# A change to a kernel

A Trainium2 kernel in raw Bass. Each change is traced through the code before it is run; then its result is given, and at the end why.

## The inputs

From the reference program:

~~~python
kernel_name = 'mk_adaln_d1_jaxref_r2_58bae6'
_drawn_inputs = setup_inputs
def setup_inputs(seed: int=0):
    np.random.seed(seed)
    _w = jnp.asarray
    def _L0_attn_setup():
        import jax, jax.numpy as jnp
        import numpy as np
        B, T, D, H = (4, 512, 512, 16)
        key = jax.random.key(seed)
        ks = jax.random.split(key, 7)
        x = jax.random.normal(ks[0], (B, T, D), dtype=jnp.float32)
        scale = 0.02
        Wq = jax.random.normal(ks[1], (D, D), dtype=jnp.float32) * scale
        Wk = jax.random.normal(ks[2], (D, D), dtype=jnp.float32) * scale
        Wv = jax.random.normal(ks[3], (D, D), dtype=jnp.float32) * scale
        bq = jax.random.normal(ks[4], (D,), dtype=jnp.float32) * scale
        bk = jax.random.normal(ks[5], (D,), dtype=jnp.float32) * scale
        bv = jax.random.normal(ks[6], (D,), dtype=jnp.float32) * scale
        temperature = jnp.ones((H, 1, 1), dtype=jnp.float32)
        return {'x': x, 'Wq': Wq, 'bq': bq, 'Wk': Wk, 'bk': bk, 'Wv': Wv, 'bv': bv, 'temperature': temperature}
    _L0_attn_in = _L0_attn_setup()
    def _L0_ffn_setup():
        import jax, jax.numpy as jnp
        import numpy as np
        CAPACITY_FACTOR = 0.5
        key = jax.random.key(seed)
        ks = jax.random.split(key, 5)
        B, S, D, F = (4, 2048, 512, 2048)
        scale_in = 1.0 / np.sqrt(D)
        scale_ff = 1.0 / np.sqrt(F)
        return {'hidden_states': jax.random.normal(ks[0], (B, S, D), dtype=jnp.float32), 'w_router': jax.random.normal(ks[1], (D,), dtype=jnp.float32) * scale_in, 'W1': jax.random.normal(ks[2], (D, F), dtype=jnp.float32) * scale_in, 'b1': jnp.zeros((F,), dtype=jnp.float32), 'W2': jax.random.normal(ks[3], (F, D), dtype=jnp.float32) * scale_ff, 'b2': jnp.zeros((D,), dtype=jnp.float32)}
    _L0_ffn_in = _L0_ffn_setup()
    _L0_c = _w((lambda *s: np.random.randn(*s).astype(np.float32) * 0.05)(8, 512))
    _L0_wmod = _w((lambda *s: np.random.randn(*s).astype(np.float32) * 0.05)(512, 6 * 512) * 512 ** (-0.5))
    _d = {'L0_attn_x': _L0_attn_in['x'], 'L0_attn_Wq': _L0_attn_in['Wq'], 'L0_attn_bq': _L0_attn_in['bq'], 'L0_attn_Wk': _L0_attn_in['Wk'], 'L0_attn_bk': _L0_attn_in['bk'], 'L0_attn_Wv': _L0_attn_in['Wv'], 'L0_attn_bv': _L0_attn_in['bv'], 'L0_attn_temperature': _L0_attn_in['temperature'], 'L0_ffn_w_router': _L0_ffn_in['w_router'], 'L0_ffn_W1': _L0_ffn_in['W1'], 'L0_ffn_b1': _L0_ffn_in['b1'], 'L0_ffn_W2': _L0_ffn_in['W2'], 'L0_ffn_b2': _L0_ffn_in['b2'], 'L0_c': _L0_c, 'L0_wmod': _L0_wmod}
    _x0 = _d['L0_attn_x']
    _d['L0_attn_x'] = jax.random.normal(jax.random.fold_in(jax.random.key(seed), 1), (8, 1024, 512), dtype=_x0.dtype)
    del _x0
    return _d
def setup_inputs(seed=0):
    import zlib
    import numpy as np
    out = dict(_drawn_inputs(seed))
    spreads = {'L0_attn_temperature': (1.0, 0.6), 'L0_ffn_b1': (0.0, 0.8), 'L0_ffn_b2': (0.0, 0.711)}
    factors = {'L0_attn_Wq': 6.634,
     'L0_attn_bq': 8.0,
     'L0_attn_Wk': 7.442,
     'L0_attn_bk': 8.0,
     'L0_attn_Wv': 7.631,
     'L0_attn_bv': 8.0}
    for name, (base, spread) in spreads.items():
        noise = np.random.default_rng([zlib.crc32(name.encode()), seed]).standard_normal(out[name].shape)
        drawn = base * np.exp(spread * noise) if base else spread * noise
        out[name] = jnp.asarray(drawn.astype(out[name].dtype))
    for name, factor in factors.items():
        out[name] = (out[name] * factor).astype(out[name].dtype)
    return out
~~~

## The kernel

This version passes the check below. Parts that the changes do not touch are left out, as marked.

~~~python
from contextlib import ExitStack
import concourse.bass as bass
from concourse import mybir
P = 128
B, T, D = 8, 1024, 512
H = 16
DH = D // H
F = 2048
KEEP = T // 2
CC = D // P
FC = F // P
HG = P // DH
TG = HG * DH * 2
SUBS = 2
PAIRS = SUBS * (T // P)
GB = T // TG
NG = B * GB
NQ = T // P
# ... lines 19 to 24 left out
TB = T // P
# ... lines 26 to 33 left out
AHEAD = 2 * SUBS
class Ranks:
    def __init__(self, nc, ctx):
# ... lines 37 to 40 left out
        self.scores = sb("scores", [P, AHEAD + 2 * NG])
        self.srow = sb("srow", [P, T])
        self.s8 = sb("s8", [P, TB])
        self.earlier = sb("earlier", [P, P], BF16)
        self.tok_i = sb("tok_i", [P, B * TB], I32)
        self.e_neg = sb("e_neg", [P, B * TB])
        self.tokens = sb("tokens", [P, B * TB, 2])
        self.tok8 = sb("tok8", [P, TB, 2])
        self.cmp_out = sb("cmp_out", [P, T], BF16)
        self.tie_out = sb("tie_out", [P, P], BF16)
        self.before = sb("before", [P, TB])
        self.above = sb("above", [P, TB])
        self.ties = sb("ties", [P, TB])
        self.rank = sb("rank", [P, TB])
        self.drop = sb("drop", [P, TB])
        self.first = sb("first", [P, 1])
        self.slot = sb("slot", [P, TB], I32)
# ... lines 58 to 61 left out
        self.s_slot = sem("s_slot")
        self.s_sel = sem("s_sel")
COUNTS = 3 * TB - 1
RANK_STEPS = 4
def count_before(nc, dve, r, t, count):
    own = t * P
    if t >= 1:
        dve.wait_ge(r.s_cmp, count(COUNTS, 3 * t - 2))
        nc.vector.tensor_scalar(r.cmp_out[:, 0:own], r.srow[:, 0:own], r.s8[:, t:t + 1], 0.0, ALU.is_ge, ALU.add,
                                accum_out=r.before[:, t:t + 1]).then_inc(r.s_cmp, 1)
def count_above(nc, dve, r, t, count):
    own = t * P
    nc.vector.tensor_scalar(r.cmp_out[:, own:T], r.srow[:, own:T], r.s8[:, t:t + 1], 0.0, ALU.is_gt, ALU.add,
                            accum_out=r.above[:, t:t + 1]).then_inc(r.s_cmp, 1)
    if t >= 1:
        dve.wait_ge(r.s_cmp, count(COUNTS, 3 * t - 1))
    nc.vector.scalar_tensor_tensor(out=r.tie_out[:], in0=r.srow[:, own:own + P], scalar=r.s8[:, t:t + 1],
                                   in1=r.earlier[:], op0=ALU.is_equal, op1=ALU.mult,
                                   accum_out=r.ties[:, t:t + 1]).then_inc(r.s_cmp, 1)
def find_slots(nc, dve, r, tokens_b, count):
    dve.wait_ge(r.s_cmp, count(COUNTS, COUNTS))
    nc.vector.tensor_tensor(r.rank[:], r.above[:], r.ties[:], ALU.add).then_inc(r.s_rank, 1)
    dve.wait_ge(r.s_rank, count(RANK_STEPS, 1))
    nc.vector.tensor_tensor(r.rank[:], r.rank[:], r.before[:], ALU.add).then_inc(r.s_rank, 1)
    dve.wait_ge(r.s_rank, count(RANK_STEPS, 2))
    nc.vector.tensor_scalar(r.drop[:], r.rank[:], float(KEEP), BIG, ALU.is_ge, ALU.mult).then_inc(r.s_rank, 1)
    dve.wait_ge(r.s_rank, count(RANK_STEPS, 3))
    nc.vector.tensor_copy(r.tok8[:], tokens_b)
    nc.vector.scalar_tensor_tensor(out=r.slot[:], in0=r.rank[:], scalar=r.first[:, 0:1], in1=r.drop[:],
                                   op0=ALU.add, op1=ALU.add).then_inc(r.s_slot, 1)
    nc.vector.tensor_scalar(r.first[:], r.first[:], float(KEEP), None, ALU.add).then_inc(r.s_rank, 1)
    dve.wait_ge(r.s_rank, count(RANK_STEPS, 4))
def store_kept(nc, r, sel_rows, tiles):
    for t in tiles:
        nc.gpsimd.indirect_dma_start(sel_rows, bass.IndirectOffsetOnAxis(r.slot[:, t:t + 1], 0), r.tok8[:, t, :], None,
                                     bounds_check=B * KEEP - 1, oob_is_err=False).then_inc(r.s_sel, 16)
def block_phases(nc, x, w_qkv, b_qkv, temperature, w_router, w_ffn, c, w_mod, out, h_rows, mod_rows, sel_rows, score_rows, r):
# ... lines 99 to 102 left out
    out_rows = out.rearrange("b t d -> (b t) d")
    sel_b = sel_rows.rearrange("(b k s) w -> b s k w", b=B, s=P)
    x_g = x.rearrange("b (g s h d t) c -> (b g) h t d s c", g=GB, s=SUBS, h=2, t=2)
    out_g = out.rearrange("b (g s h d t) c -> (b g) h t d s c", g=GB, s=SUBS, h=2, t=2)
    h_g = h_rows.rearrange("(n s h d t) c -> n h t d s c", n=NG, s=SUBS, h=2, t=2)
    with ExitStack() as ctx:
# ... lines 109 to 116 left out
        room2 = sb("room2", [P, 2 * FC * D], F16)
        room3 = sb("room3", [P, 2, CC, D], F32)
        assert 3 * W_LEN + 2 * H_LEN == 2 * CC * F and S_LEN + 4 * KV_LEN == 2 * FC * D
# ... lines 120 to 133 left out
        xt = [room3[:, (i + 1) // 2, 2 * ((i + 1) % 2):2 * ((i + 1) % 2) + 2, :] for i in range(3)] + [sb("xt3", [P, SUBS, D], F32)]
        xhat = room3[:, 0, 0:2, :]
        stats1 = sb("stats1", [P, SUBS, 6], F32)
        mv1 = sb("mv1", [P, SUBS, 2], F32)
        var1 = sb("var1", [P, SUBS], F32)
        nmean1 = sb("nmean1", [P, SUBS], F32)
        rstd1 = sb("rstd1", [P, SUBS], F32)
# ... lines 141 to 147 left out
        probs = sb("probs", [P, PROBS, T], F32)
# ... lines 149 to 151 left out
        x2 = [sb(f"x2_{i}", [P, SUBS, D], F32) for i in range(2)]
        stats2 = sb("stats2", [P, SUBS, 6], F32)
        mv2 = sb("mv2", [P, SUBS, 2], F32)
        var2 = sb("var2", [P, SUBS], F32)
        nmean2 = sb("nmean2", [P, SUBS], F32)
        rstd2 = sb("rstd2", [P, SUBS], F32)
        hbuf = sb("hbuf", [P, 2, SUBS, D], F32)
        base = sb("base", [P, 2, SUBS, D], F32)
# ... lines 160 to 171 left out
        w2_16 = room2[:].rearrange("p (z f n) -> p z f n", z=2, f=FC)
        stage = room3
        b1_col = sb("b1_col", [P, FC], F32)
# ... lines 175 to 233 left out
        s_stk = [[[sem(f"s_stk{k}{i}{s}") for s in range(SUBS)] for i in range(2)] for k in range(2)]
# ... lines 235 to 248 left out
        s_sc = sem("s_sc")
        s_exps = sem("s_exps")
        s_tok = sem("s_tok")
# ... lines 252 to 278 left out
        pv_done = sem("pv_done")
        acc_free = sem("acc_free")
# ... lines 281 to 286 left out
        s_xh2 = sem("s_xh2")
        s_hm = sem("s_hm")
        post_done = sem("post_done")
# ... lines 290 to 300 left out
        def ring_at(p, h2):
            u = 2 * p + h2
            return u + (u >= T_AT)
        def freed(b, g, v):
            return b * (GB * RING) + (g * RING + v + 1)
        def unit_no(b, g, u):
            return b * (GB * UNITS) + (g * UNITS + u + 1)
        def pair_no(b, g, p):
            return b * (GB * PAIRS) + (g * PAIRS + p + 1)
        def slot(g, v):
            return sc[:, (g * RING + v) % SLOTS, :]
        assert GB * RING % SLOTS == 0 and GB * UNITS % PROBS == 0
        ALL_PAIRS = NG * PAIRS + LAG
# ... lines 314 to 319 stand in the diff
            return n * per + off
        def only(per, off):
            return off
        first_ps = sc[:, 0, 0:D // 2]
        first_t = sc[:, 0, D:D + 2 * P]
        late_ps = sc[:, 1, 0:D]
        kv_first = [pj[:], sc[:, 1, D:2 * D], sc[:, 0, 0:D], acc[:]]
        q_first = [pj[:], sc[:, 1, D:2 * D]]
        @block.sync
        def _(sp):
            for i in range(2):
                sp.sem_inc(s_st[i], 16)
            def load_x(i, n):
# ... lines 333 to 361 left out
            def store_rows(n, par):
                for h2 in range(2):
                    for t in range(2):
                        at = DH * (2 * h2 + t)
                        sp.dma_start(h_g[n, h2, t], hbuf[at:at + DH, par]).then_inc(s_st[par], 16)
                        sp.dma_start(out_g[n, h2, t], base[at:at + DH, par]).then_inc(s_st[par], 16)
# ... lines 368 to 380 left out
            def store_scores(k):
                with nc.allow_non_contiguous_dma(reason="4 byte scores, a few thousand in all"):
                    sp.dma_start(score_rows[k].rearrange("(t p) -> p t", p=P), scores[:, bass.ds(k * TB + AHEAD, TB)]).then_inc(s_sc, 16)
            def load_scores(bat):
                sp.dma_start(r.srow[:], score_rows[bat].partition_broadcast(P)).then_inc(r.s_srow, 16)
            def load_kept(n):
                with nc.allow_non_contiguous_dma(reason="number and weight of 512 tokens"):
                    sp.wait_ge(r.s_sel, 16 * TB * (n + 1))
                    sp.dma_start(kept[:, n % 2], sel_b[n]).then_inc(s_kept[n % 2], 16)
            def load_weights(j):
                k = j // 2
                if j % 2 == 0:
                    src = W1[:, k * D:(k + 1) * D].rearrange("(c p) n -> p c n", p=P)
                else:
                    src = W2[k * 4 * P:(k + 1) * 4 * P, :].rearrange("(k p) n -> p k n", p=P)
                if j >= 2:
                    sp.wait_ge(w_lo, j - 1)
                sp.dma_start(stage[:, j % 2], src).then_inc(s_stage[j], 16)
            def body(b, last):
                ahead = [number(b * GB + g + 3 if g + 3 < GB else ((b + 1) % B) * GB + (g + 3) % GB) for g in range(GB)]
                before = [number(b * GB + g - 1 if g >= 1 else ((b + B - 1) % B) * GB + GB - 1) for g in range(GB)]
                batch_before = number((b + B - 1) % B)
                for g in range(GB):
# ... lines 404 to 416 stand in the diff
                    sp.wait_ge(x2_done, b * GB + g + 1)
                    if not (last and g >= GB - 3):
                        load_x((g + 3) % 4, ahead[g])
                    if last and g == GB - 1:
                        load_weights(1)
# ... lines 422 to 430 stand in the diff
                    if g == 1:
                        store_scores(batch_before)
            for b in range(B - 1):
                body(b, False)
            body(LAST, True)
            load_weights(3)
            sp.wait_ge(pv_done, ALL_PAIRS)
            sp.dma_start(b2_row, b2.partition_broadcast(P)).then_inc(s_b, 16)
# ... lines 439 to 454 stand in the diff
                    if n >= 1:
                        sp.wait_ge(s_gbb2, n)
                    sp.dma_start(gb_row[:, (n + 1) % 2], mod_rows[n + 1, 3].partition_broadcast(P)).then_inc(s_gb[(n + 1) % 2], 16)
            for i in range(2):
                sp.wait_ge(s_st[i], 128 * (NG // 2 + i) + 16)
                sp.wait_ge(s_out[i], 16 * KT * B // 2)
        def stk_count(b, g):
            return b * (128 * GB // 2) + 128 * (g // 2 + 1)
        @block.tensor
        def _(pe):
            def scores_of(b, g, p, h2):
                v = ring_at(p, h2)
# ... lines 467 to 495 left out
            def transposes(dst):
                for cc in range(CC):
                    for s in range(SUBS):
                        mm = nc.tensor.transpose(dst[:, (cc * SUBS + s) * P:(cc * SUBS + s + 1) * P],
# ... lines 500 to 544 left out
            for s in range(SUBS):
# ... lines 546 to 567 left out
            def body(b, last):
                for g in range(GB):
                    n4 = b * (GB * 4) + 4 * (g + 1)
                    n2 = b * (GB * 2) + 2 * (g + 1)
                    nxt = (g + 1) % 2
                    end = last and g == GB - 1
                    for p in range(PAIRS):
# ... lines 575 to 579 left out
                        if p in (LAG, LAG + NQ):
                            pe.wait_ge(acc_free, b * (GB * SUBS) + g * SUBS + (p - LAG) // NQ + 2)
                        products((p - LAG) % PAIRS).then_inc(pv_done, 1)
                        scores_of(b, g, p, 1)
                        if end:
                            if p in KEPT_AT:
                                cc = KEPT_AT.index(p)
                                if cc == 0:
                                    pe.wait_ge(q_evac, 2 * NG)
# ... lines 589 to 591 left out
                        elif p < 12:
                            if p % 3 == 0:
# ... lines 594 to 596 left out
                                else:
                                    pe.wait_ge(kv_evac, n4 + p // 3)
                                piece = kv_slice(nxt, p // 3)
                                next(piece)
                            elif p % 3 == 1:
# ... lines 602 to 604 left out
                        elif p % 2 == 0:
                            if p == 12:
                                pe.wait_ge(kv_evac, n4 + 4)
                            else:
                                pe.wait_ge(q_evac, n2 + 1)
                            piece = q_slice(nxt, (p - 12) // 2)
# ... lines 611 to 613 left out
                        if 2 * p + 2 == T_AT and not (last and g >= GB - 2):
# ... lines 615 to 619 left out
            body(LAST, True)
# ... lines 621 to 623 left out
            def ff1(n, f):
                if n == 0 and f == 0:
                    pe.wait_ge(slot_free, ALL_FREED)
                if n or f >= 2:
                    pe.wait_ge(gelu_done, nth(n, FC, f - 1))
# ... lines 629 to 637 left out
            def ff2_of(n, f, kts=range(KT)):
                if n == 0 and f % 4 == 0:
                    pe.wait_ge(w_lo, 2 * (f // 4) + 2)
                pe.wait_ge(g_split, nth(n, FC, f + 1))
                for kt in kts:
                    if n and f == 0:
                        pe.wait_ge(acc_out, nth(n - 1, KT, kt + 1))
                    for t, (a, z) in enumerate(((0, 0), (0, 1), (1, 0))):
                        mm = nc.tensor.matmul(ff2[kt], g16[:, nth(n, FC, f) % 3, a, kt * P:(kt + 1) * P], w2_16[:, z, f, :],
                                              start=(f == 0 and t == 0), stop=(f == FC - 1 and t == 2))
                    if f == FC - 1:
                        mm.then_inc(ff2_pe, 1)
            for n in ORDER:
                for f in range(FC):
# ... lines 652 to 654 left out
                    elif n:
                        ff2_of(n - 1, FC - 2 + f)
                    cc = f - KEPT_FROM[n > 0]
                    if n + 1 < B and 0 <= cc < CC:
                        if n == 0 and cc == 1:
                            pe.wait_ge(acc_free, 2 * NG + 1)
# ... lines 661 to 663 left out
            for kt in range(KT):
                ff2_of(B - 1, FC - 2, [kt])
                ff2_of(B - 1, FC - 1, [kt])
        @block.scalar
        def _(act):
# ... lines 669 to 676 left out
            for hq in range(HG):
                part = slice(DH * hq, DH * (hq + 1))
# ... lines 679 to 741 left out
            def body(b, last):
                for g in range(GB):
                    n4 = b * (GB * 4) + 4 * (g + 1)
                    n2 = b * (GB * 2) + 2 * (g + 1)
                    end = last and g == GB - 1
                    for p in range(PAIRS):
                        exp_unit(b, g, p, 0)
                        if p < 12 and p % 3 == 2 and not end:
                            evac_kv((g + 1) % GB, p // 3, n4 + p // 3 + 1, n4 + p // 3 - 1)
                        if (p == 13 or p == 15) and not end:
                            evac_q((g + 1) % 2, (p - 13) // 2, n2 + (p - 13) // 2 + 1)
                        if last and g == 1 and p == 2:
                            act.wait_ge(s_dot, 2 * (NG - 3) + 1)
                            nc.scalar.activation(r.e_neg[:, 0:LAST * TB], scores[:, AHEAD:AHEAD + LAST * TB], ACT.Exp, scale=-1.0).then_inc(s_exps, 1)
                        if end and p == 3:
                            for k in range(2):
                                for s in range(SUBS):
                                    act.wait_ge(s_stk[k][1][s], stk_count(LAST, GB - 1))
                            high_part(0)
                        if end and p == 11:
                            high_part(1)
                        if end and p - 1 in KEPT_AT:
                            kept_high(0, KEPT_AT.index(p - 1), aux[0])
                        no_entry = last and g >= GB - 2
# ... lines 766 to 774 left out
            body(LAST, True)
            high_part(2)
            act.wait_ge(s_d, 1)
            nc.scalar.activation(warm2[:], warm2[:], ACT.Gelu_apprx_tanh)
            act.wait_ge(s_b, 16)
            HIGH_AT = {2: 3, 4: 4, 6: 5, 7: 6, 9: 7}
            for n in ORDER:
                for f in range(FC):
                    q = nth(n, FC, f)
                    if q >= 2:
                        act.wait_ge(g_split, q - 1)
                    act.wait_ge(ff1_pe, q + 1)
                    nc.scalar.activation(g32[:, f % 2, :], ff[f % 2], ACT.Gelu_apprx_tanh, bias=b1_col[:, f:f + 1],
# ... lines 788 to 794 stand in the diff
                    if n + 1 < B and 0 <= cc < CC:
                        kept_high(n + 1, cc, aux[cc % 2])
        @block.vector
        def _(dve):
            nc.vector.memset(warm[:], 0.0).then_inc(s_const, 1)
            nc.vector.memset(minus_half[:], -0.5).then_inc(s_const, 1)
            nc.vector.memset(warm2[:], 0.0).then_inc(s_d, 1)
            nc.vector.memset(r.before[:, 0:1], 0.0)
            nc.vector.memset(r.first[:], 0.0)
            nc.vector.memset(cT[:], 0.0)
            nc.vector.memset(one_row[:], 0.0).then_inc(s_one, 1)
            dve.wait_ge(s_one, 1)
            nc.vector.memset(one_row[2 * DH:3 * DH], 1.0).then_inc(s_one, 1)
# ... lines 808 to 817 left out
            def wait_alone(s, count):
                dve.wait_ge(s, count)
                dve.sem_inc(s_idle, 1)
# ... lines 821 to 823 left out
            def aggregate(count):
                wait_alone(s_bn1, count * 2)
                for s in range(SUBS):
                    st = nc.vector.bn_aggr(mv1[:, s, :], stats1[:, s, :])
                st.then_inc(s_agg1, 1)
            for s in range(SUBS):
# ... lines 830 to 833 left out
            for m, add in ((1, 1.0), (0, 0.0)):
                now = mod_now[:, (1 - m) * CC:(2 - m) * CC].rearrange("p (h k) -> p h k", h=2)
                last = nc.vector.tensor_scalar(now, cols[:, m, :, :, 0], add, None, ALU.add)
            last.then_inc(s_now, 1)
            for m, add in ((1, 1.0), (0, 0.0)):
                part = slice((1 - m) * CC, (2 - m) * CC)
                after = mod_table[:, B, part].rearrange("p (h k) -> p h k", h=2)
                nc.vector.tensor_scalar(after, cols[:, m, :, :, B - 1], add, None, ALU.add)
                for h in range(2):
                    table = mod_table[:, 0:B, (1 - m) * CC + 2 * h:(1 - m) * CC + 2 * h + 2].rearrange("p b k -> p k b")
                    last = nc.vector.tensor_scalar(table, cols[:, m, h, :, 0:B], add, None, ALU.add)
            last.then_inc(s_table, 1)
# ... lines 846 to 854 left out
            for g in range(GB):
                last = nc.vector.tensor_scalar(k_bias[:, g, :], bk_stage, temp_col[:, g:g + 1], None, ALU.mult)
            last.then_inc(s_bias, 1)
            dve.wait_ge(s_xhat, 1)
            for s in range(SUBS):
# ... lines 860 to 896 left out
            def dot_router(s, b, g):
                nc.vector.scalar_tensor_tensor(out=dot_out[:, s], in0=hbuf[:, (g + 1) % 2, s, :], scalar=1.0, in1=router_row[:],
                                               op0=ALU.mult, op1=ALU.mult,
                                               accum_out=scores[:, bass.ds(b * (2 * GB) + 2 * g + s + SUBS, 1)]).then_inc(s_dot, 1)
# ... lines 901 to 905 left out
            def stats_of_x2(b, g, s):
                dve.wait_ge(x2_done, b * GB + g + 1)
                nc.vector.bn_stats(stats2[:, s, :], x2[(g + 1) % 2][:, s, :]).then_inc(s_bn2, 1)
            def aggregate2(b, g):
                wait_alone(s_bn2, b * (2 * GB) + 2 * (g + 1))
                for s in range(SUBS):
                    st = nc.vector.bn_aggr(mv2[:, s, :], stats2[:, s, :])
                st.then_inc(s_agg2, 1)
# ... lines 914 to 927 left out
            for s in range(SUBS):
# ... lines 929 to 932 left out
            nc.vector.tensor_copy(r.tokens[:, :, 0], r.tok_i[:]).then_inc(s_tok, 1)
            def weights(part, count):
                dve.wait_ge(s_exps, count)
                nc.vector.tensor_scalar(r.e_neg[:, part], r.e_neg[:, part], 1.0, None, ALU.add).then_inc(s_tok, 1)
                dve.wait_ge(s_tok, 2 * count)
                nc.vector.reciprocal(r.tokens[:, part, 1], r.e_neg[:, part]).then_inc(s_tok, 1)
            def low_part(j):
                k = j // 2
                dve.wait_ge(w_hi, j + 1)
                if j % 2 == 0:
                    hi, lo = (w1_16[:, z, :, k * D:(k + 1) * D] for z in range(2))
                else:
                    hi, lo = (w2_16[:, z, 4 * k:4 * (k + 1), :] for z in range(2))
                nc.vector.scalar_tensor_tensor(out=lo, in0=stage[:, j % 2], scalar=WS, in1=hi, op0=ALU.mult,
                                               op1=ALU.subtract).then_inc(w_lo, 1)
            def numbers(n):
                dve.wait_ge(s_kept[n % 2], 16 * (n // 2 + 1))
                nc.vector.tensor_copy(kept_i[:, n % 2], kept[:, n % 2, :, 0]).then_inc(s_ids, 1)
# ... lines 951 to 986 stand in the diff
                        if p == 3:
                            gated(b, g - 1, 1)
                        if p == 11:
                            gated(b, g, 0)
                        row_max(b, g, p, 1)
                        if p % 2 == 0:
# ... lines 993 to 1001 stand in the diff
                                dve.wait_ge(s_xhat, b * GB + g + 3)
# ... lines 1003 to 1013 stand in the diff
                            kept_low(0, CC - 1, aux[0])
            for b in range(B - 1):
                body(b, False)
            body(LAST, True)
# ... lines 1018 to 1024 stand in the diff
                if t == 0:
                    nc.vector.tensor_copy(r.s8[:], scores[:, n * TB + AHEAD:(n + 1) * TB + AHEAD]).then_inc(s_s8, 1)
                    dve.wait_ge(s_s8, n + 1)
                    dve.wait_ge(r.s_srow, 16 * (n + 1))
                count_before(nc, dve, r, t, count)
                count_above(nc, dve, r, t, count)
                if t == TB - 1:
                    find_slots(nc, dve, r, r.tokens[:, n * TB:(n + 1) * TB, :], count)
            def update_parts(n):
                par = n % 2
                if n == 0:
                    for i in range(2):
                        dve.wait_ge(s_st[i], 128 * (NG // 2 + i) + 16)
# ... lines 1038 to 1060 left out
            for n in ORDER:
                for f in range(FC):
                    q = nth(n, FC, f)
                    dve.wait_ge(gelu_done, q + 1)
                    nc.vector.tensor_copy(g16[:, q % 3, 0, :], g32[:, f % 2, :]).then_inc(g_hi, 1)
                    dve.wait_ge(g_hi, q + 1)
                    nc.vector.tensor_tensor(g16[:, q % 3, 1, :], g32[:, f % 2, :], g16[:, q % 3, 0, :], ALU.subtract).then_inc(g_split, 1)
                    if n and f == 1:
                        for kt in range(KT):
                            update_scaled(n - 1, kt)
                        for kt in range(KT):
                            update_added(n - 1, kt)
                    if n == 0:
                        if f in LOW_AT and f <= 2:
# ... lines 1075 to 1093 stand in the diff
                            for t in (2 * f - 4, 2 * f - 3):
                                count_tile(n + 1, t)
                        if f == 9:
                            numbers(n + 1)
                    cc = f - KEPT_FROM[n > 0]
                    if n + 1 < B and 0 <= cc < CC:
                        kept_low(n + 1, cc, aux[cc % 2])
                    if f == (FC - 1 if n + 1 < B else TB):
                        update_parts(n)
            for kt in range(KT):
                update_scaled(B - 1, kt)
                update_added(B - 1, kt)
        @block.gpsimd
        def _(pool):
# ... lines 1108 to 1115 left out
            for j in range(P // DH):
                h2, t = j // 2, j % 2
                rows_j = slice(DH * j, DH * (j + 1))
                nc.gpsimd.iota(r.tok_i[rows_j], pattern=[[P, B * TB]], base=2 * DH * h2 + t, channel_multiplier=2)
                part = r.earlier[rows_j].rearrange("q (h t d) -> q h t d", h=2, t=2)
                last = nc.gpsimd.affine_select(out=part, in_=part, compare_op=ALU.is_gt, fill=0.0, base=2 * DH * h2 + t,
                                               pattern=[[-2 * DH, 2], [-1, 2], [-2, DH]], channel_multiplier=2)
            last.then_inc(r.s_const, 1)
# ... lines 1124 to 1127 left out
            def wait_alone(s, count):
                pool.wait_ge(s, count)
                pool.sem_inc(s_idle, 1)
            def normed(dst, src, mv, var, nmean, rstd, s_agg, s_var, s_r, s_out, count):
# ... lines 1132 to 1137 left out
                for s in range(SUBS):
                    last = nc.gpsimd.tensor_scalar(dst[:, s, :], src[:, s, :], nmean[:, s:s + 1], rstd[:, s:s + 1], ALU.add, ALU.mult)
                last.then_inc(s_out, 1)
# ... lines 1141 to 1145 left out
            def split_kv(g, kk, count, own):
                dst = (k16, v16)[kk // 2][:, :, (kk % 2) * D:(kk % 2 + 1) * D]
                row = k_bias[:, g, :] if kk < 2 else v_bias[:]
                pool.wait_ge(kv_evac, count)
                nc.gpsimd.tensor_tensor(kv32[kk % 2][:], kv32[kk % 2][:], row, ALU.add).then_inc(kv_bias, 1)
                wait_alone(kv_bias, own)
                nc.gpsimd.tensor_scalar(dst[:, 0], kv32[kk % 2][:], 1.0, 1.0, ALU.mult, ALU.mult).then_inc(kv_hi, 1)
                pool.wait_ge(kv_hi, own)
                nc.gpsimd.tensor_tensor(dst[:, 1], kv32[kk % 2][:], dst[:, 0], ALU.subtract).then_inc(kv_split, 1)
# ... lines 1155 to 1166 left out
            for kk in range(2):
                split_kv(0, kk, kk + 1, kk + 1)
# ... lines 1169 to 1171 left out
            def residual(b, g):
                x2_b = x2[(g + 1) % 2]
                pool.wait_ge(acc_free, b * (GB * SUBS) + g * SUBS + 2)
                nc.gpsimd.tensor_tensor(x2_b[:], x2_b[:], xt[(g + 3) % 4][:], ALU.add).then_inc(x2_done, 1)
            def normed_before(b, g):
                par = (g + 1) % 2
                pool.wait_ge(s_st[par], b * (128 * GB // 2) + 128 * (g // 2) + 16)
                normed(hbuf[:, par], x2[par], mv2, var2, nmean2, rstd2, s_agg2, s_var2, s_r2, s_xh2, b * GB + g + 1)
            def times_row(dst, a, row, op, done):
                nc.gpsimd.tensor_tensor(dst, a, rows[:, row:row + 1, :].broadcast_to([P, SUBS, D]), op).then_inc(s_hm, 1)
                pool.wait_ge(s_hm, done)
            def h_times(b, g):
                h = hbuf[:, (g + 1) % 2]
                if g == 1:
                    pool.wait_ge(s_rows, b * 48 + 48)
                pool.wait_ge(s_xh2, b * GB + g + 1)
                times_row(h, h, 1, ALU.mult, b * (3 * GB) + 3 * g + 1)
            def h_plus(b, g):
                h = hbuf[:, (g + 1) % 2]
                times_row(h, h, 2, ALU.add, b * (3 * GB) + 3 * g + 2)
            def base_times(b, g):
                par = (g + 1) % 2
                times_row(base[:, par], hbuf[:, par], 3, ALU.mult, b * (3 * GB) + 3 * g + 3)
            def base_plus(b, g):
                par = (g + 1) % 2
                nc.gpsimd.tensor_tensor(base[:, par], base[:, par], x2[par][:], ALU.add).then_inc(post_done, 1)
            def behind_qn(b, g, j):
                wait_alone(qn_done, b * (GB * PAIRS // 2) + g * (PAIRS // 2) + j + 2)
# ... lines 1200 to 1202 left out
            def gather_h(n, src):
                par = n % 2
                wait_alone(s_ids, n + 1)
                for kt in range(KT):
                    nc.gpsimd.indirect_dma_start(hs[par][:, kt, :], None, src,
                                                 bass.IndirectOffsetOnAxis(kept_i[:, par, kt:kt + 1], 0)).then_inc(s_gh[par], 16)
            def gather_base(par, src):
                for kt in range(KT):
                    nc.gpsimd.indirect_dma_start(bs[par][:, kt, :], None, src,
                                                 bass.IndirectOffsetOnAxis(kept_i[:, par, kt:kt + 1], 0)).then_inc(s_gbs[par], 16)
            def body(b, last):
                for g in range(GB):
                    n4 = b * (GB * 4) + 4 * (g + 1)
                    n3 = b * GB + g + 3
                    nxt = (g + 1) % GB
                    prep = not (last and g >= GB - 2)
                    end = last and g == GB - 1
                    behind_qn(b, g, 0)
# ... lines 1221 to 1271 stand in the diff
                    nc.gpsimd.indirect_dma_start(out_rows, bass.IndirectOffsetOnAxis(kept_i[:, n % 2, kt:kt + 1], 0),
                                                 y[n % 2][:, kt, :], None).then_inc(s_out[n % 2], 16)
            for n in ORDER:
# ... lines 1275 to 1289 stand in the diff
    mod_rows = nc.dram_tensor("mod_rows", (B, 4, D), F32, kind="Internal").ap()
    sel_rows = nc.dram_tensor("sel_rows", (B * KEEP, 2), F32, kind="Internal").ap()
    score_rows = nc.dram_tensor("score_rows", (B, T), F32, kind="Internal").ap()
    with ExitStack() as ctx:
        r = Ranks(nc, ctx)
        block_phases(nc, x, (Wq, Wk, Wv), (bq, bk, bv), temperature, w_router, (W1, b1, W2, b2), c, wmod, out, h_rows, mod_rows,
                     sel_rows, score_rows, r)
_INS = ['L0_attn_x', 'L0_attn_Wq', 'L0_attn_bq', 'L0_attn_Wk', 'L0_attn_bk', 'L0_attn_Wv', 'L0_attn_bv', 'L0_attn_temperature',
        'L0_ffn_w_router', 'L0_ffn_W1', 'L0_ffn_b1', 'L0_ffn_W2', 'L0_ffn_b2', 'L0_c', 'L0_wmod']
def kernel(**inputs):
    import numpy as _np
    import concourse.bacc as _bacc
    from concourse import mybir as _mybir
# ... lines 1303 to 1309 left out
    args.append(nc.dram_tensor("out_0", (B, T, D), F32, kind="ExternalOutput").ap())
# ... lines 1311 to 1313 left out
~~~

## The check

Each version is built for the chip and then run in the instruction-level simulator with its race detector on. The run must end, and the outputs must be finite and agree with the reference within bounds. A version can fail by a data race, a semaphore race, a deadlock, NaN or inf, wrong values, a read of memory that it has not written, or a refusal by the build. The simulator fills memory that was never written with NaN and refuses most reads of bytes that still belong to an earlier tile.

## Change 1, to the kernel above

~~~diff
--- before.py
+++ after.py
@@ -314,6 +314,7 @@
         ALL_FREED = SLOTS + NG * RING
         LAST = B - 1
         KEPT_AT = (6, 9, 12, 14)
+        RANK_FROM = NG - 4 - (2 * TB - 2)
         ORDER = range(B)
         KEPT_FROM = (FC - CC, FC - CC - 1)
         def nth(n, per, off):
@@ -404,13 +405,13 @@
                     if g == 0:
                         sp.wait_ge(acc_free, b * (GB * SUBS) + 2)
                         sp.dma_start(rows[:, 0, :], mod_rows[b, 0].partition_broadcast(P)).then_inc(s_ga, 16)
-                    if last and g == 0:
-                        sp.wait_ge(s_sc, 16 * (B - 1))
+                    if b == RANK_FROM // GB and g == 0:
+                        sp.wait_ge(s_sc, 16 * b)
                         load_scores(0)
-                    if last and g == GB - 1:
-                        load_kept(0)
+                    if last and g == GB - 2:
                         sp.wait_ge(t_pe, NG)
                         load_weights(0)
+                    if last and g == GB - 1:
                         sp.wait_ge(r.s_slot, 1)
                         sp.wait_ge(s_sc, 16 * B)
                         load_scores(1)
@@ -422,9 +423,12 @@
                         load_weights(2)
                     else:
                         replicate((g + 1) % 2, 0, b * GB * 4 + 4 * (g + 1) + 2)
+                        if last and g == GB - 2:
+                            load_kept(0)
                         replicate((g + 1) % 2, 1, b * GB * 4 + 4 * (g + 1) + 4)
-                    sp.wait_ge(post_done, b * GB + g + 1)
-                    store_rows(before[g], (g + 1) % 2)
+                    if not (last and g == GB - 1):
+                        sp.wait_ge(post_done, b * GB + g + 1)
+                        store_rows(before[g], (g + 1) % 2)
                     if g == 0:
                         for j in range(1, 4):
                             sp.dma_start(rows[:, j, :], mod_rows[b, j].partition_broadcast(P)).then_inc(s_rows, 16)
@@ -439,16 +443,19 @@
             sp.dma_start(gb_row[:, 0], mod_rows[0, 3].partition_broadcast(P)).then_inc(s_gb[0], 16)
             for j in range(4, 7):
                 load_weights(j)
+            load_kept(1)
+            load_weights(7)
             for n in ORDER:
-                if n + 1 < B:
-                    load_kept(n + 1)
                 if n == 0:
-                    load_weights(7)
+                    sp.wait_ge(post_done, NG)
+                    store_rows(NG - 2, (NG - 2) % 2)
                     sp.wait_ge(post_done, NG + 1)
                     store_rows(NG - 1, (NG - 1) % 2)
                     sp.wait_ge(s_dot, 2 * NG + 3)
                     store_scores(B - 1)
                     sp.wait_ge(s_sc, 16 * (B + 1))
+                elif n + 1 < B:
+                    load_kept(n + 1)
                 if n + 2 < B:
                     load_scores(n + 2)
                 if n + 1 < B:
@@ -788,7 +795,7 @@
                                          scale=1.0 / WS).then_inc(gelu_done, 1)
                     if n == 0 and f in HIGH_AT:
                         high_part(HIGH_AT[f])
-                    if n == 0 and f == 10:
+                    if n == 0 and f == 14:
                         act.wait_ge(s_dot, 2 * NG + 3)
                         nc.scalar.activation(r.e_neg[:, LAST * TB:], scores[:, AHEAD + LAST * TB:], ACT.Exp, scale=-1.0).then_inc(s_exps, 1)
                     cc = f - KEPT_FROM[n > 0]
@@ -951,36 +958,22 @@
             def kept_low(n, cc, src):
                 dve.wait_ge(ft_hi, nth(n, CC, cc + 1))
                 nc.vector.tensor_tensor(fT16[n % 2][1][:, cc, :], src, fT16[n % 2][0][:, cc, :], ALU.subtract).then_inc(ft_lo, 1)
-            def rank_first(g, p):
-                if g == 0 and p == 6:
+            def rank_first(n):
+                if n == 0:
                     nc.vector.tensor_copy(r.s8[:], scores[:, AHEAD:AHEAD + TB]).then_inc(s_s8, 1)
                     dve.wait_ge(s_s8, 1)
                     dve.wait_ge(r.s_srow, 16)
-                    count_above(nc, dve, r, 0, only)
-                if g == 0 and p in (8, 12):
-                    count_before(nc, dve, r, 1 + (p - 8) // 4, only)
-                if g == 0 and p in (10, 14):
-                    count_above(nc, dve, r, 1 + (p - 10) // 4, only)
-                if g == 1 and p in (0, 4, 8, 12):
-                    count_before(nc, dve, r, 3 + p // 4, only)
-                if g == 1 and p in (2, 6, 10, 14):
-                    count_above(nc, dve, r, 3 + p // 4, only)
-                if g == 1 and p == 5:
-                    weights(slice(0, LAST * TB), 1)
-                if g == 2 and p == 0:
-                    count_before(nc, dve, r, 7, only)
-                if g == 2 and p == 2:
-                    count_above(nc, dve, r, 7, only)
-                if g == 2 and p == 4:
-                    dve.wait_ge(s_tok, 3)
-                    find_slots(nc, dve, r, r.tokens[:, 0:TB, :], only)
+                if n % 2 == 1:
+                    count_before(nc, dve, r, (n + 1) // 2, only)
+                else:
+                    count_above(nc, dve, r, n // 2, only)
             def body(b, last):
                 for g in range(GB):
                     load = not (last and g >= GB - 3)
                     end = last and g == GB - 1
                     for p in range(PAIRS):
                         row_max(b, g, p, 0)
-                        if end and p == 2:
+                        if last and g == GB - 2 and p == 14:
                             numbers(0)
                         if end and p - 2 in KEPT_AT[:CC - 1]:
                             kept_low(0, KEPT_AT.index(p - 2), aux[0])
@@ -993,9 +986,9 @@
                             q_over_sums(b, g - (p == 0), (p // 2 - 1) % (PAIRS // 2))
                         if p == 1:
                             dot_router(1, b, g - 1)
-                        if p == 5 or p == 7:
+                        if (p == 5 or p == 7) and not end:
                             stats_of_x2(b, g, (p - 5) // 2)
-                        if p == 7:
+                        if p == 7 and not end:
                             aggregate2(b, g)
                         if (p == 9 or p == 13) and load:
                             if p == 9:
@@ -1003,11 +996,16 @@
                             stats_of_x((g + 3) % 4, (p - 9) // 4, b * 64 + 64 * ((g + 3) // 4 + 1))
                         if p == 14 and load:
                             aggregate(b * GB + g + 4)
-                        if p == 15:
+                        if p == 15 and not end:
                             dve.wait_ge(s_hm, b * (3 * GB) + 3 * g + 2)
                             dot_router(0, b, g)
-                        if last:
-                            rank_first(g, p)
+                        if p == 8 and 0 <= b * GB + g - RANK_FROM < 2 * TB - 1:
+                            rank_first(b * GB + g - RANK_FROM)
+                        if last and g == 1 and p == 6:
+                            weights(slice(0, LAST * TB), 1)
+                        if last and g == 1 and p == 8:
+                            dve.wait_ge(s_tok, 3)
+                            find_slots(nc, dve, r, r.tokens[:, 0:TB, :], only)
                         if end and p == 7:
                             low_part(0)
                         if end and p == PAIRS - 1:
@@ -1018,7 +1016,6 @@
             q_over_sums(B, -1, PAIRS // 2 - 1)
             low_part(1)
             gated(B, -1, 1)
-            dot_router(1, B, -1)
             def count_tile(n, t):
                 def count(per, off):
                     return nth(n, per, off)
@@ -1075,19 +1072,28 @@
                             low_part(LOW_AT[f])
                         if f == 5:
                             for s in range(SUBS):
+                                stats_of_x2(LAST, GB - 1, s)
+                            aggregate2(LAST, GB - 1)
+                        if f == 9:
+                            dve.wait_ge(s_xh2, NG)
+                            for s in range(SUBS):
                                 stats_of_x2(B, 0, s)
                             aggregate2(B, 0)
                         for t in TILES_AT.get(f, ()):
                             count_tile(1, t)
                         if f in LOW_AT and f > 2:
                             low_part(LOW_AT[f])
-                        if f == 9:
+                        if f == 10:
+                            dve.wait_ge(s_hm, LAST * (3 * GB) + 3 * (GB - 1) + 2)
+                            for s in range(SUBS):
+                                dot_router(s, LAST, GB - 1)
+                        if f == 13:
                             dve.wait_ge(s_hm, B * (3 * GB) + 2)
                             for s in range(SUBS):
                                 dot_router(s, B, 0)
-                        if f == 10:
+                        if f == 8:
                             numbers(1)
-                        if f == 12:
+                        if f == FC - 1:
                             weights(slice(LAST * TB, B * TB), 2)
                     elif n + 1 < B:
                         if 2 <= f < 6:
@@ -1221,51 +1227,59 @@
                     if prep:
                         pool.wait_ge(t_pe, b * GB + g + 2)
                         normed_x((g + 2) % 4, n3)
-                    behind_qn(b, g, 1)
+                    if last and g == GB - 2:
+                        store_kept(nc, r, sel_rows, range(2, 4))
                     if end:
                         gather_h(0, h_rows[0:T])
-                    else:
-                        split_kv(nxt, 0, n4 + 1, n4 + -1)
+                    behind_qn(b, g, 1)
+                    if not end:
+                        split_kv(nxt, 0, n4 + 1, n4 + 1 - 2)
+                    if last and g == GB - 2:
+                        store_kept(nc, r, sel_rows, range(4, 6))
                     behind_qn(b, g, 2)
                     residual(b, g)
+                    if last and g == GB - 2:
+                        store_kept(nc, r, sel_rows, range(6, TB))
+                    if end:
+                        break
                     behind_qn(b, g, 3)
-                    if not end:
-                        split_kv(nxt, 1, n4 + 2, n4 + 0)
+                    split_kv(nxt, 1, n4 + 2, n4 + 2 - 2)
                     normed_before(b, g)
-                    if last and g == GB - 2:
-                        wait_alone(r.s_slot, 1)
-                        store_kept(nc, r, sel_rows, range(0, TB // 4))
                     behind_qn(b, g, 4)
-                    if not end:
-                        split_kv(nxt, 2, n4 + 3, n4 + 1)
+                    split_kv(nxt, 2, n4 + 3, n4 + 3 - 2)
                     h_times(b, g)
                     behind_qn(b, g, 5)
                     h_plus(b, g)
-                    if not end:
-                        split_kv(nxt, 3, n4 + 4, n4 + 2)
+                    split_kv(nxt, 3, n4 + 4, n4 + 4 - 2)
                     behind_qn(b, g, 6)
                     if prep:
                         split_hT(g % 2, n3, (slot_free, freed(b, g, T_AT) + SLOTS))
                     base_times(b, g)
-                    if last and g == GB - 2:
-                        store_kept(nc, r, sel_rows, range(TB // 4, TB // 2))
                     behind_qn(b, g, 7)
                     base_plus(b, g)
-                    if last and g == GB - 2:
-                        store_kept(nc, r, sel_rows, range(TB // 2, TB))
+                    if last and g == GB - 3:
+                        wait_alone(r.s_slot, 1)
+                        store_kept(nc, r, sel_rows, range(0, 2))
             for b in range(B - 1):
                 body(b, False)
             body(LAST, True)
-            residual(B, 0)
             wait_alone(pv_done, ALL_PAIRS)
             gather_base(0, out_rows[0:T])
+            residual(B, 0)
             wait_alone(r.s_slot, 2)
             store_kept(nc, r, sel_rows, range(TB))
+            normed_before(LAST, GB - 1)
+            h_times(LAST, GB - 1)
+            h_plus(LAST, GB - 1)
+            gather_h(1, h_rows[0:2 * T])
+            base_times(LAST, GB - 1)
+            base_plus(LAST, GB - 1)
             normed_before(B, 0)
             h_times(B, 0)
             h_plus(B, 0)
             base_times(B, 0)
             base_plus(B, 0)
+            gather_base(1, out_rows[0:2 * T])
             def scatter(n):
                 for kt in range(KT):
                     wait_alone(y_done, nth(n, KT, kt + 1))
@@ -1275,15 +1289,14 @@
                 if n:
                     scatter(n - 1)
                     wait_alone(s_out[(n - 1) % 2], 16 * KT * ((n - 1) // 2 + 1))
-                if n + 1 < B:
-                    if n:
-                        wait_alone(r.s_slot, n + 2)
-                        store_kept(nc, r, sel_rows, range(TB))
-                    else:
+                if n and n + 1 < B:
+                    wait_alone(r.s_slot, n + 2)
+                    store_kept(nc, r, sel_rows, range(TB))
+                    if n == B - 2:
                         for i in range(2):
                             pool.wait_ge(s_st[i], 128 * (NG // 2 + i) + 16)
-                    gather_h(n + 1, h_rows)
-                    gather_base((n + 1) % 2, out_rows)
+                    gather_h(n + 1, h_rows[0:(n + 2) * T])
+                    gather_base((n + 1) % 2, out_rows[0:(n + 2) * T])
             scatter(B - 1)
 def bass_adaln_block(nc, x, Wq, bq, Wk, bk, Wv, bv, temperature, w_router, W1, b1, W2, b2, c, wmod, out):
     h_rows = nc.dram_tensor("h_rows", (B * T, D), F32, kind="Internal").ap()
~~~

### Trace

1. Hunks in order.
 - RANK_FROM is added.
 - SP: load_scores(0) moves to b == RANK_FROM // GB; load_weights(0) and load_kept(0) move to g == GB-2; the last store_rows of the body moves after it; load_kept(1) goes before load_weights(7).
 - ACT: the Exp of the last batch moves from f 10 to f 14.
 - DVE: rank_first becomes one call per group; numbers(0) moves earlier; stats, aggregate and dots of (LAST, GB-1) go to f 5 and f 10, those of (B, 0) to f 9 and f 13; numbers(1) to f 8; weights to f 15.
 - Pool: store_kept spreads over groups 29 and 30; group 31 breaks after residual; its norm chain goes after the body; gather_h(1) and gather_base(1) leave the loop; gathers get sliced sources.

2. Rank schedule. TB=8, NG=32, so RANK_FROM = 32-4-14 = 14, that is b=3, g=2. Steps 0..14 run at groups 14..28, at p == 8. Step 0 is above(0), step 1 before(1), step 2 above(1), step 13 before(7), step 14 above(7). s_cmp rises 2, 3, 5, ..., 23 = COUNTS, the order of the old code. `find_slots` at group 29 p 8 waits 23, after group 28. Closed.

3. Does srow hold batch 0 at group 14? `sp.wait_ge(s_sc, 16 * b)` with b=3 is 48. store_scores ran at g == 1 of b=0 (row 7, overwritten later), b=1 (row 0) and b=2 (row 1): exactly three stores, so 48 means all have landed. The load precedes DVE's `dve.wait_ge(r.s_srow, 16)`. load_scores(1) still waits s_slot 1 before overwriting. Closed.

4. Tokens. ACT at group 29 p 2 waits s_dot 59; after group 28 the count is 58, and p 1 of group 29 makes 59. weights at p 6 takes s_tok from 1 to 3; p 8 waits 3. No cycle, since ACT's p 2 needs nothing of DVE's p 6.

5. load_weights(0) at group 30 writes stage[:, 0] = room3[:, 0], which holds xhat and xt[0]. The last xt[0] reader is residual(LAST, 1), x2_done 30; SP waited 30 in its g=1 iteration. xhat's last transpose is t_pe 32, which the retained wait names; prep ends at g=1. xt[1] and xt[2] lie in stage[:, 1], still loaded after x2_done 32. Closed.

6. Can load_kept(0) between the replicates hang group 30? It needs s_sel 128. Pool issues tiles 0,1 at the end of group 29, then 2..3, 4..5 and 6..7, all before `split_kv(nxt, 1, ...)`. The first replicate asks count n4+2, which that split gives, so the stores were issued already. DVE's numbers(0) at p 14 depends on this chain; behind_qn(3) asks qn_done 240+5, from an earlier even p. No loop appears. tok8 and slot are rewritten by find_slots for batch 1 only after numbers(0), which implies s_sel 128.

7. Removed waits at group 31. SP no longer waits post_done 32 there, because base_plus(LAST, 3) now runs later. before[3] was group 30 with parity 0; the new `store_rows(NG - 2, (NG - 2) % 2)` is the same. Store counts: parity 1 has 16 in the body plus one, parity 0 has 15 plus one, giving 2192 and 2064. The DVE wait 128*(16+i)+16 matches.

8. Pool tail. normed_before(LAST, 3) waits s_st[0] >= 7*256+128+16 = 1936 = 15 stores, exact. normed_before(B, 0) waits s_st[1] >= 2064 = 16 stores, all issued in the body. base_plus gives post_done 32 then 33. hbuf[1]'s last DVE read, the dot at group 31 p 1, precedes s_agg2.

9. mv2 is rewritten by aggregate2(B, 0): is pool still reading it for (LAST, 3)? The body ordered this by s_hm at p 15, now absent for the last group. The new `dve.wait_ge(s_xh2, NG)` at f 9 closes it: the 32nd s_xh2 comes with the finished norm. s_bn2 goes 64, then 66, as the waits ask.

10. Dots. Group 31 p 1 leaves s_dot 63; f 10 makes 65 after s_hm 84+9+2 = 95; f 13 makes 67 after s_hm 98. ACT at f 14 and SP both ask 67. Columns follow b*8+2g+s+2, so (LAST,3) fills 64,65 and (B,0) fills 66,67: the last batch's tail. weights at f 15 waits s_exps 2, given by ACT in f 14 before gelu of f 15. Closed.

11. Cycle in the first FFN batch? DVE f 8 numbers(1) needs load_kept(1), which needs load_weights(6), hence w_lo 5, and s_sel 256, hence s_slot 2. ACT's high_part(6) at f 7 in the passing code needed w_lo 5 by then, so that part holds. s_slot 2 must come from count_tile(1, 7) by f 8; TILES_AT's definition is left out. The old high_part(7) at f 9 behind load_kept(1) proves only f <= 9. Pool from s_slot 2 onward needs aggregate f 5, s_ids 2 from f 8, and aggregate f 9; DVE f 10 and f 13 wait on those in order. SP stores after load_weights(7), w_lo 6. No cycle in printed lines.

12. Gather slices. gather_h(1, h_rows[0:2*T]) excludes rows of groups 30 and 31 still being stored; batch 1 indices are below 2048 and offset zero. Batches 0 and 1 landed under earlier s_st waits. The last gather, n == 6, waits s_st for all stores. scatter(0) comes after y_done, which follows DVE's s_st wait. The definitions of hs and bs are left out; gather_base(0) keeps its pv_done wait, though it now precedes residual(B, 0), and hs[1], bs[1] are written before the last stores finish. Any aliasing there is not shown; x2, hbuf and base are separate `sb` allocations.

13. srow reload: load_scores(2) at n=0 still follows load_kept(1), so s_slot 2 has passed. load_kept(2) at n=1 runs as before under `elif`. At n=1, pool waits s_slot 3 as before.

14. Weighing: every count traced agrees, and the shifted chains form no cycle in printed lines. The riskiest new access is mv2's rewrite for (B, 0), closed by `dve.wait_ge(s_xh2, NG)`. What remains is unprinted: TILES_AT against numbers(1) at f 8, and placement of hs and bs. The forecast is a pass, with a hang as the likeliest failure.

Verdict before the run: it passes the check (chance of passing: 77 in 100).

### Result

The version failed with a data race.

~~~text
RaceCondition: Single-core race (core 0)
WRITE(x2_1) without proper synchronization with prior op READ(x2_1) which is Pool instruction #946, but this WRITE is only synchronized with Pool instructions through #945.
Prior Instruction I-26553 :  PL TensorTensor out=[dt.float32@base_set+1024:[[2048, 128], [1, 1024]]] in=[dt.float32@base_set+1024:[[2048, 128], [1, 1024]], dt.float32@x2_1_set:[[1024, 128], [1, 1024]]] op=AluOpType.add  update:S[post_done]++1
Current Instruction I-22630 : DVE TensorTensor wait:S[pv_done]>=508 out=[dt.float32@x2_1_set:[[1024, 128], [1, 512]]] in=[dt.float32@acc_set:[[512, 128], [1, 512]], dt.float32@rows_set:[[2048, 128], [1, 512]]] op=AluOpType.mult  update:S[acc_free]++1
~~~

## Trying a fix

The WRITE is DVE's `gated(b, g, 0)` in group 31: its `pv_done` wait is 508 = 31*16 + 12, at p 11, and it writes the first 512 elements of `x2[1]`. The READ is Pool's #946, `base_plus(LAST, GB - 2)`, which reads `x2[1]` and raises `post_done` to 31; DVE is synchronized only through #945. In the passing version `stats_of_x2` at p 5 waited for `x2_done` 32, and its `residual` follows that `base_plus` in Pool's queue. The change's `and not end` removed this wait with the statistics. A repair must order Pool's read before the write. Waiting for `x2_done` NG just before this call restores the lost edge, keeps the statistics at f 5, and covers the later `gated(B, -1, 1)` on the other half too.

~~~diff
--- before.py
+++ after.py
@@ -981,4 +981,6 @@
                             gated(b, g - 1, 1)
                         if p == 11:
+                            if end:
+                                dve.wait_ge(x2_done, NG)
                             gated(b, g, 0)
                         row_max(b, g, p, 1)
~~~

Count 32 comes from `residual(LAST, GB - 1)`, behind `base_plus` of group 30, so the write is ordered after the read. That residual needs `s_ids` 1, `acc_free` 64 and `behind_qn` of 2, all given before p 11; the passing version waited for it at p 5. A new cycle is therefore unlikely. The larger risk is a second race or hang hidden so far: left-out aliases of `hs` and `bs`, or `TILES_AT` against f 8. Chance of passing: 72 in 100.

The patched version passed the check.

The pass confirms that ordering the group 31 write after `x2_done` 32 removes the race, and the forecast's hidden second fault or hang did not appear; the patched version was not run on a chip. It is a cure. It asks slightly more than the read needs, since DVE also waits for `residual(LAST, GB - 1)`. "all given before p 11" rests partly on left-out bodies.

## Why change 1 failed

The deciding rule, from the message, is that a write must be ordered after the completion of another engine's earlier read of the same bytes. Before the change the wait inside the statistics also protected the reuse of the buffer; moved to f 5, it came after p 11, and nothing printed between replaced it.

A chip is not settled. No printed semaphore makes DVE wait for the add, and the Trainium skill (GPSIMD engine) says that a Pool instruction's completion gates what waits on its semaphore and does not hold back the next Pool instruction. Whether the timing could ever let the write overtake the read is not run.

The trace in hindsight. Step 9 asked what the removed p 15 wait had ordered for mv2, which is too narrow: no step listed what else left with `if (p == 5 or p == 7) and not end:`. Step 7, headed "Removed waits at group 31", treated SP's post_done only. Step 12 called x2 a separate allocation but never followed its two-buffer reuse.

The printed code was enough to raise the doubt, though the body of `gated` is left out. `base_plus` reads `x2[par][:]`, `residual` shows that group g finishes the preceding group's buffer, so group 31 refills x2[1], and `gated(b, g, 0)` still runs at p 11 of the last group. Searching for a DVE wait on x2_done or post_done between the add of group 30 and that write finds none in the printed lines.

Step 14's choice of mv2 as the riskiest new access was therefore wrong. So were its forecast of a pass, its guess that a hang was the likeliest failure, and its claim that what remained open was `TILES_AT` and the placement of hs and bs; the patched version passes with both untouched. The counts in steps 2, 3, 8 and 10 recount correctly.

To carry over. When a change postpones a consumer in one iteration, list every wait inside the postponed helper and ask which later reads and writes, on that engine or on engines that wait for it, relied on it; here it was a write that reuses the other x2 buffer, after that buffer's previous reader.
